# A change to a kernel

A Trainium2 kernel in raw Bass. Each change is traced through the code before it is run; then its result is given, and at the end why.

## The inputs

From the reference program:

~~~python
kernel_name = 'mk_flamingo_gated_d2_seqx_r8_0a5cc0'
~~~

The reference program's inputs, by name, type and shape:

~~~text
x: float32 [16, 64, 512]
ctx_4096: float32 [16, 64, 512]
mask_BxSxS2_ff0: float32 [16, 64, 64]
g_xattn: float32 [2]
g_ffn: float32 [2]
L0_xattn_wq: float32 [512, 4096]
L0_xattn_wk: float32 [512, 1024]
L0_xattn_wv: float32 [512, 1024]
L0_xattn_wo: float32 [4096, 512]
L0_ffn_Wg: float32 [1376, 512]
L0_ffn_Wu: float32 [1376, 512]
L0_ffn_Wd: float32 [512, 1376]
L1_xattn_Wq: float32 [64, 64]
L1_xattn_bq: float32 [64]
L1_xattn_Wk: float32 [64, 64]
L1_xattn_bk: float32 [64]
L1_xattn_Wv: float32 [64, 64]
L1_xattn_bv: float32 [64]
L1_ffn_W_base: float32 [512, 512]
L1_ffn_b_base: float32 [512]
L1_ffn_lora_A: float32 [16, 8, 512]
L1_ffn_lora_B: float32 [16, 512, 8]
L1_ffn_router_W: float32 [16, 512]
L1_ffn_router_b: float32 [16]
L1_ffn_domain_prior: float32 [16]
L1_ffn_active: int32 [4]
~~~

## The kernel

This version passes the check below. Parts that the changes do not touch are left out, as marked.

~~~python
from contextlib import ExitStack
import numpy as np
import concourse.bass as bass
from concourse import mybir
ALU = mybir.AluOpType
ACT = mybir.ActivationFunctionType
F32 = mybir.dt.float32
F32R = mybir.dt.float32r
BF16 = mybir.dt.bfloat16
I32 = mybir.dt.int32
AX_X = mybir.AxisListType.X
P = 128
B, S, D = 16, 64, 512
NT = B * S // P
DC = D // P
HQ, HKV, DH = 32, 8, 128
NPAIR = HQ // 2
UNITS = 2
UT = NT // UNITS
HALF = 512
EPS = 1e-5
# ... lines 22 to 24 left out
FGROUPS = [(0, 512), (512, 512), (1024, F - 1024)]
# ... lines 26 to 31 left out
def f32(ap):
    return ap.bitcast(F32)
# ... lines 34 to 44 left out
    def sb(self, name, shape, dt=F32, stack=None):
        return (stack or self.stack).enter_context(self.nc.sbuf_tensor(name, shape, dt))
    def ps(self, name, shape, dt=F32, stack=None):
        return (stack or self.stack).enter_context(self.nc.psum_tensor(name, shape, dt))
    def sem(self, name):
        return self.stack.enter_context(self.nc.semaphore(name))
def mm3(pe, out, a_hi, a_lo, b_hi, b_lo, first, last):
    pe.matmul(out, a_hi, b_hi, start=first, stop=False)
    pe.matmul(out, a_hi, b_lo, start=False, stop=False)
    return pe.matmul(out, a_lo, b_hi, start=False, stop=last)
def attention_block(cx, K, x_dram, ctx_dram, mask_dram, wq_dram, wk_dram, wv_dram, wo_dram, trig_dram,
                    ffn_dram):
    nc = cx.nc
    with ExitStack() as st:
        def sb(name, shape, dt=F32):
            return cx.sb(name, shape, dt, st)
# ... lines 61 to 63 left out
        wkv_raw = [area.take(f"wkv_raw{i}", [P, DC, DH]) for i in range(2)]
# ... lines 65 to 69 left out
        trig = sb("trig", [P, 2, S])
        wq_raw = sb("wq_raw", [P, 2, DC, 2 * DH])
        wq_hi = [sb(f"wq_hi{i}", [P, DC, 2 * DH], F32R) for i in range(2)]
        wq_lo = [sb(f"wq_lo{i}", [P, DC, 2 * DH], F32R) for i in range(2)]
        wo_raw = sb("wo_raw", [P, 2, 2, D])
        wo_hi = [sb(f"wo_hi{i}", [P, 2, D], F32R) for i in range(2)]
        wo_lo = [sb(f"wo_lo{i}", [P, 2, D], F32R) for i in range(2)]
# ... lines 77 to 79 left out
        vT = sb("vT", [P, HALF])
        v_nat = sb("v_nat", [P, NT, DH])
        rope_cos = sb("rope_cos", [P, 2, HALF])
        rope_swap = sb("rope_swap", [P, 2, HALF])
        prob = [sb(f"prob{i}", [P, UT, 2, S]) for i in range(2)]
        row_max = sb("row_max", [P, 2, 2 * UT])
        row_inv = sb("row_inv", [P, 2, 2 * UT])
# ... lines 87 to 94 stand in the diff
        stats = sb("stats", [P, NT, 6])
        meanvar = sb("meanvar", [P, NT, 2])
        rstd = sb("rstd", [P, NT])
        var_eps = sb("var_eps", [P, NT])
        bank = [cx.ps(f"bank{i}", [P, HALF], F32, st) for i in range(8)]
        proj, score, trans, av, wo_ps = bank[0:2], bank[2], bank[3], bank[4:6], bank[6:8]
        transB = [trans[:, q * 2 * P:(q + 1) * 2 * P].bitcast(BF16).rearrange("p (c n) -> p c n", c=DC) for q in range(2)]
        sem = cx.sem
        s_ctx_in = [sem(f"s_ctx_in{i}") for i in range(4)]
        s_x_in = [sem(f"s_x_in{i}") for i in range(4)]
        s_const_in = sem("s_const_in")
        s_wq_in = [sem(f"s_wq_in{i}") for i in range(2)]
        s_wo_in = [sem(f"s_wo_in{i}") for i in range(2)]
        s_wkv_in = [sem(f"s_wkv_in{i}") for i in range(2)]
        s_trig_in = sem("s_trig_in")
# ... lines 110 to 120 stand in the diff
        s_proj_read = sem("s_proj_read")
        s_vT = sem("s_vT")
        s_v = sem("s_v")
# ... lines 124 to 141 left out
        PIECES = [("w", w, r, 0, D, P if r < FT - 1 else FL) for w in range(2) for r in range(FT)]
# ... lines 143 to 150 left out
        def column(p):
            kind, w, r = PIECES[p][:3]
# ... lines 153 to 158 left out
        FIRST = [("k", 0), ("v", 0), ("k", 1), ("v", 1), ("q", 0, 0), ("q", 1, 0), ("q", 0, 1), ("q", 1, 1),
                 ("Q", 0, 0), ("Q", 1, 0), ("Q", 0, 1), ("Q", 1, 1)]
        LATER = [("k", 0), ("q", 0, 0), ("q", 1, 0), ("k", 1), ("q", 0, 1), ("q", 1, 1), ("v", 0),
                 ("Q", 0, 0), ("Q", 1, 0), ("v", 1), ("Q", 0, 1), ("Q", 1, 1)]
# ... lines 163 to 179 stand in the diff
                return g, 0
            if g > 0 and (jp, u) == (0, 1):
                return g, 1
            return None
        def next_unit(jp, u):
            return (jp, u + 1) if u < UNITS - 1 else (1 - jp, 0)
        def run_groups(body):
            for g in range(HKV):
                body(g, g == HKV - 1)
        def run_slots(slot):
            for g in range(HKV):
                for s in slots(g, g == HKV - 1):
                    slot(g, g == HKV - 1, *s)
        NQP = 2
        block = st.enter_context(nc.Block())
        @block.sync
        def _(sp):
# ... lines 197 to 202 left out
            def load_wq(j, par):
                sp.dma_start(wq_raw[:, par], wq_v[:, :, bass.ds(j * 2 * DH, 2 * DH)]).then_inc(s_wq_in[par], 16)
            def load_wo(j, par):
                sp.dma_start(wo_raw[:, par], wo_v[:, bass.ds(j * 2, 2), :]).then_inc(s_wo_in[par], 16)
            def load_wkv(g, which):
                src = (wk_v, wv_v)[which][:, :, bass.ds(g * DH, DH)]
                sp.dma_start(wkv_raw[which][:, :, :], src).then_inc(s_wkv_in[which], 16)
            def load_ctx(i):
                sp.dma_start(ctx_nat[i // 2][:, 2 * (i % 2):2 * (i % 2) + 2, :], ctx_v[:, 2 * i:2 * i + 2, :]
                             ).then_inc(s_ctx_in[i], 16)
            def load_x(i):
# ... lines 214 to 223 stand in the diff
            load_wq(1, 1)
            load_wo(0, 0)
# ... lines 226 to 234 stand in the diff
                    else:
                        sp.wait_ge(s_p_quant, n_quant(p - 3) + 1)
                src = ffn_dram[w][r * P:r * P + rows, lo:lo + n]
                sp.dma_start(w_raw[p % 3][0:rows, 0:n], src).then_inc(s_p_in[p % 3], 16)
            def store_piece(p):
                kind, w, r, lo, n, rows = PIECES[p]
                if kind == "max":
# ... lines 242 to 244 left out
                if kind == "w":
# ... lines 246 to 248 left out
                k, kl, c0, cols = n // P, n % P, lo // P, slice(r * P, (r + 1) * P)
                sp.dma_start(K.T_dram[2][:, c0:c0 + k, cols], w_out[q % 2][:, 0:k, :]).then_inc(s_p_out[q % 2], 16)
                if kl:
                    sp.dma_start(K.T_dram[2][0:kl, c0 + k, cols], w_out[q % 2][0:kl, k, :]
                                 ).then_inc(s_p_out[q % 2], 16)
            def next_weights(m, u):
                g, jp = m // 2, m % 2
                if jp == 1 and u == 0 and g + 2 < HKV:
                    sp.wait_ge(s_wkv_lo, 2 * g + 4)
# ... lines 258 to 275 stand in the diff
                if (p := piece_at(V + 1)) is not None and p > 0:
                    load_piece(p)
                if (p := piece_at(V - 3)) is not None:
# ... lines 279 to 292 left out
            sp.wait_ge(s_proj, NI * (HKV - 1) + pos_of(HKV - 1, "v", 1) + 1)
# ... lines 294 to 298 left out
            sp.wait_ge(s_proj, NI * HKV)
            sp.wait_ge(s_p_row, 5 * 16)
            for dst, src in zip(K.W.row + [K.W.row_d], K.scale_dram):
                sp.dma_start(dst[:, :], src.partition_broadcast(P)).then_inc(K.s_w_in, 16)
            load_base(sp, K.raw1, K.a)
        @block.tensor
        def _(pe):
            pe.wait_ge(K.s_ident, 2)
            def transpose_tile(n):
                t = n % NT
                if n < NT:
                    pe.wait_ge(s_ctx_in[t // 2], 16)
# ... lines 311 to 330 stand in the diff
                    hf, w = ITEMS[G][pos][1], int(kind == "v")
                    wh, wl, ah, al = wkv_hi[w], wkv_lo[w], ctxT_hi, ctxT_lo
                    cols = slice(0, DH)
                else:
                    h, hf = ITEMS[G][pos][1:]
# ... lines 336 to 346 stand in the diff
                pe.wait_ge(s_rope, 2 * NR * G + 2 * max(ridx(G, pos_of(G, *i)) for i in need) + 2)
                if U > 0:
                    pe.wait_ge(s_soft, 5 * (U - 1) + 1)
                for n in range(2 * UT):
                    b = 2 * UT * u + n
                    mm = pe.matmul(score[:, n * S:(n + 1) * S], q_rope[jp][:, b], k_rope[:, b * S:(b + 1) * S],
                                   start=True, stop=True)
                mm.then_inc(s_score, 1)
            def v_transpose(G, hf, out):
                pos = pos_of(G, "v", hf)
                pe.wait_ge(s_proj_read, NI * G + pos + 1)
                for tl in range(UT):
                    mm = pe.transpose(out[:, tl * P:(tl + 1) * P], vT[:, tl * P:(tl + 1) * P], K.ident[:, :])
                mm.then_inc(s_vT, 1)
# ... lines 361 to 367 stand in the diff
                        pe.wait_ge(s_oT_hi, 2 * U + 2)
                    pe.wait_ge(s_acc, UT * U + tl + 1)
                    for h in range(2):
                        pe.matmul(out, oT_hi[:, tl, h], wo_hi[jp][:, h, :], start=(h == 0), stop=False)
                        pe.matmul(out, oT_hi[:, tl, h], wo_lo[jp][:, h, :], start=False, stop=False)
                    if tl == 0:
                        pe.wait_ge(s_oT_lo, 2 * U + 2)
                    for h in range(2):
                        mm = pe.matmul(out, oT_lo[:, tl, h], wo_hi[jp][:, h, :], start=False, stop=(h == 1))
                    mm.then_inc(s_wo, 1)
            def weight_transposes(p):
                if p is None or PIECES[p][0] == "max":
# ... lines 380 to 386 left out
                    mm = pe.transpose(transB[q % 2][0:wd, c, 0:rows], w_quant[q % 2][0:rows, c * P:c * P + wd],
                                      K.ident_b[0:rows, 0:rows])
                mm.then_inc(s_p_T, 1)
# ... lines 390 to 399 stand in the diff
            for n in range(UT + 2, NT):
                transpose_tile(n)
# ... lines 402 to 423 stand in the diff
                    output(U - 1)
                if (v := v_of_slot(g, jp, u)) is not None:
                    v_transpose(*v, proj[pos_of(v[0], "v", v[1]) % 2])
# ... lines 427 to 429 left out
                for tl in range(UT):
                    mm = pe.transpose(trans[:, tl * P:(tl + 1) * P], prob[u][:, tl], K.ident[:, :])
                mm.then_inc(s_probT, 1)
                if U < 2 * NPAIR - 1:
                    score_unit(g if (jp, u) != (1, UNITS - 1) else g + 1, *next_unit(jp, u))
# ... lines 435 to 453 left out
        def _(act):
            def wq_piece(par, nth, c):
                if c == 0:
                    act.wait_ge(s_wq_in[par], 16 * (nth + 1))
                act.copy(wq_hi[par][:, 2 * c:2 * c + 2, :], wq_raw[:, par, 2 * c:2 * c + 2, :]).then_inc(s_wq_hi, 1)
            def wo_piece(par, nth, c):
                if c == 0:
                    act.wait_ge(s_wo_in[par], 16 * (nth + 1))
                act.copy(wo_hi[par][:, c, :], wo_raw[:, par, c, :]).then_inc(s_wo_hi, 1)
            def wkv_piece(G, which):
                act.wait_ge(s_wkv_in[which], 16 * (G + 1))
                act.copy(wkv_hi[which][:, :, :], wkv_raw[which][:, :, :]).then_inc(s_wkv_hi, 1)
            def hi_tile(n):
                t = n % NT
                dst = ctxT_hi if n < NT else xnT_hi
                act.wait_ge(s_tr, n + 1)
                act.copy(dst[:, :, t * P:(t + 1) * P], bank[4 + n % 4][:, :].rearrange("p (c t) -> p c t", c=DC)
                         ).then_inc(s_tr_hi, 1)
            def evacuate(G, pos):
                bankp, stream = proj[pos % 2], NI * G + pos
                if ITEMS[G][pos][0] == "v":
                    act.wait_ge(s_proj, stream + 1)
                    act.copy(vT[:, :], bankp[:, :]).then_inc(s_proj_read, 1)
                else:
                    r = NR * G + ridx(G, pos)
                    act.wait_ge(s_cos, r + 1)
                    if r >= 2:
                        act.wait_ge(s_rope, 2 * r - 2)
                    rp = r % 2
                    act.copy(rope_swap[0:64, rp, :], bankp[64:128, :])
                    act.copy(rope_swap[64:128, rp, :], bankp[0:64, :]).then_inc(s_proj_read, 1)
            def v_copy(G, hf, src):
                act.wait_ge(s_vT, 2 * G + hf + 1)
                act.copy(v_nat[:, UT * hf:UT * hf + UT, :], src[:, :].rearrange("p (t d) -> p t d", t=UT)).then_inc(s_v, 1)
            def exp_unit(U):
                act.wait_ge(s_soft, 5 * U + 3)
                act.activation(prob[U % 2][:, :, :, :], prob[U % 2][:, :, :, :], ACT.Exp).then_inc(s_exp, 1)
# ... lines 491 to 535 stand in the diff
                    return
                act.wait_ge(s_p_scale, column(p) + 1)
                if kind == "d":
                    act.wait_ge(s_p_in[p % 3], 16 * (p // 3 + 1))
                raw = w_raw[p % 3][0:rows, 0:n]
                act.activation(raw, raw, ACT.Copy, bias=MAGIC, scale=w_inv[0:rows, column(p):column(p) + 1]
                               ).then_inc(s_p_shift, 1)
            def evict(p):
                kind, w, r, lo, n, rows = PIECES[p]
                if kind == "max":
# ... lines 546 to 555 left out
            def body(g, last):
                for jp, u, U, items in slots(g, last):
# ... lines 558 to 566 left out
                    act.copy(probT[:, :, :], trans[:, :].rearrange("p (t n) -> p t n", t=UT)).then_inc(s_probT_sb, 1)
# ... lines 568 to 581 left out
                    if (p := piece_at(2 * U - 1)) is not None:
                        evict(p)
                    for G, pos in items[1:]:
                        evacuate(G, pos)
            run_groups(body)
        @block.vector
        def _(dve):
            def lo_tile(n):
                t = n % NT
                hi, lo = (ctxT_hi, ctxT_lo) if n < NT else (xnT_hi, xnT_lo)
                dve.wait_ge(s_tr_hi, n + 1)
# ... lines 593 to 618 stand in the diff
                rp = r % 2
                dve.wait_ge(s_proj, NI * G + pos + 1)
                if r >= 2:
                    dve.wait_ge(s_rope, 2 * r - 2)
                dve.tensor_tensor(out=rope_cos[:, rp, :].rearrange("p (b s) -> p b s", s=S),
                                  in0=proj[pos % 2][:, :].rearrange("p (b s) -> p b s", s=S),
                                  in1=cos_b, op=ALU.mult).then_inc(s_cos, 1)
            def soft_first(U):
# ... lines 627 to 636 left out
                dve.tensor_tensor(out=pr, in0=pr, in1=row_max[:, u, :].unsqueeze(2).to_broadcast([P, n, S]),
                                  op=ALU.subtract).then_inc(s_soft, 1)
            def soft_sum(U):
# ... lines 640 to 642 left out
                dve.tensor_reduce(out=row_max[:, u, :], in_=pr, op=ALU.add, axis=AX_X).then_inc(s_soft, 1)
                dve.wait_ge(s_soft, 5 * U + 4)
                dve.reciprocal(row_inv[:, u, :], row_max[:, u, :]).then_inc(s_soft, 1)
            def accumulate(T, t):
# ... lines 647 to 671 stand in the diff
                kind, w, r, lo, n, rows = PIECES[p]
                if kind == "d":
                    return
                v, j = n_small(p), lo // HALF
                dve.wait_ge(s_p_in[p % 3], 16 * (p // 3 + 1))
                dve.tensor_reduce(out=w_amax[0:rows, j:j + 1], in_=w_raw[p % 3][0:rows, 0:n], op=ALU.max, axis=AX_X,
                                  apply_absolute_value=True).then_inc(s_p_amax, 1)
                v += 1
                if kind == "max":
                    if lo + n < F:
# ... lines 682 to 693 left out
            def to_int(p):
                kind, w, r, lo, n, rows = PIECES[p]
# ... lines 696 to 703 left out
            def slot(g, last, jp, u, U, items):
# ... lines 705 to 715 left out
                for par in range(2):
                    dve.tensor_tensor(out=oT_lo[:, :, :, par, :],
                                      in0=av[par][:, :].rearrange("p (t h q) -> p t h q", t=UT, h=2),
                                      in1=f32(oT_hi[:, :, :, par, :]), op=ALU.subtract).then_inc(s_oT_lo, 1)
# ... lines 720 to 734 left out
            for t in range(UT):
                dve.wait_ge(s_acc, UT * (2 * NPAIR - 2) + t + 3)
                dve.bn_stats(K.stats[:, t, :], K.x[:, t, :]).then_inc(s_x_stat, 1)
            for t in range(UT):
                dve.wait_ge(s_x_stat, t + 1)
                dve.bn_aggr(K.meanvar[:, t, :], K.stats[:, t, :]).then_inc(s_x_stat, 1)
            dve.wait_ge(s_x_stat, 2 * UT)
            dve.tensor_scalar(K.var_eps[:, 0:UT], K.meanvar[:, 0:UT, 1], EPS, None, ALU.add).then_inc(s_x_stat, 1)
# ... lines 743 to 745 left out
        def _(pool):
            def lo_piece(hi, lo, raw, s_hi, s_lo, value):
                pool.wait_ge(s_hi, value)
# ... lines 749 to 758 stand in the diff
                         2 * G + which + 1)
            def rotate(G, pos):
                it, r = ITEMS[G][pos], NR * G + ridx(G, pos)
                rp = r % 2
                sw = rope_swap[:, rp, :].rearrange("p (b s) -> p b s", s=S)
                pool.wait_ge(s_proj_read, NI * G + pos + 1)
                pool.tensor_tensor(out=sw, in0=sw, in1=sin_b, op=ALU.mult).then_inc(s_rope, 1)
                pool.wait_ge(s_rope, 2 * r + 1)
                if it[0] == "k":
                    dst = k_rope[:, it[1] * HALF:(it[1] + 1) * HALF].rearrange("p (b s) -> p b s", s=S)
                else:
                    dst = q_rope[int(it[0] == "Q")][:, it[2] * HALF // S:(it[2] + 1) * HALF // S, it[1], :]
                pool.tensor_tensor(out=dst, in0=rope_cos[:, rp, :].rearrange("p (b s) -> p b s", s=S), in1=sw,
                                   op=ALU.add
                                   ).then_inc(s_rope, 1)
            def normalise(U):
                u, n = U % 2, 2 * UT
                pr = prob[u][:, :, :, :].rearrange("p t b k -> p (t b) k")
                pool.wait_ge(s_soft, 5 * U + 5)
                pool.tensor_tensor(out=pr, in0=pr, in1=row_inv[:, u, :].unsqueeze(2).to_broadcast([P, n, S]),
# ... lines 779 to 785 stand in the diff
            pool.memset(K.ident[:, :], 0.0).then_inc(K.s_ident, 1)
            pool.wait_ge(K.s_ident, 1)
# ... lines 788 to 791 left out
            pool.memset(K.minus_half[:, :], -0.5).then_inc(K.s_ident, 1)
            pool.memset(K.log_eps[:, :], LOG_EPS).then_inc(K.s_ident, 1)
# ... lines 794 to 815 stand in the diff
                        wq_piece(jp, 2 * g + jp + 2, u)
                    if not last and jp == 0:
                        wkv_piece(g + 1, u)
                    if U < 2 * NPAIR - 1:
                        normalise(U + 1)
                    for k, (G, pos) in enumerate(items):
                        if ITEMS[G][pos][0] != "v":
                            rotate(G, pos)
                        if k == 0 and not (last and jp == 1):
                            wo_piece(1 - jp, 2 * g + jp + 1, u)
# ... lines 826 to 841 left out
    R, sb = Raw1(), area.take
# ... lines 843 to 851 left out
def load_block1(sp, W, R, a):
    def load(dst, src):
        sp.dma_start(dst, src).then_inc(R.s_in, 16)
# ... lines 855 to 870 left out
def tail_block(cx, K, W, W1, R, ctx_dram, out_dram):
    nc = cx.nc
    with ExitStack() as st:
        def sb(name, shape, dt=F32):
            return cx.sb(name, shape, dt, st)
# ... lines 876 to 896 left out
        base_hi, base_lo = (sb(f"l1_base_{n}", [P, DC, D], F32R) for n in ("hi", "lo"))
        low_hi, low_lo = (sb(f"l1_low_{n}", [P, DC, NLOW], F32R) for n in ("hi", "lo"))
# ... lines 899 to 910 left out
        stats, meanvar = sb("b_stats", [P, NT, 6]), sb("b_meanvar", [P, NT, 2])
        var_eps, rstd = sb("b_var_eps", [P, NT]), sb("b_rstd", [P, NT])
        xn = sb("b_xn", [P, D])
# ... lines 914 to 934 left out
        sem = cx.sem
# ... lines 936 to 958 left out
        s_stat, s_rstd, s_xn = sem("s_b_stat"), sem("s_b_rstd"), sem("s_b_xn")
# ... lines 960 to 970 left out
        def after(eng, s, value):
            if value > 0:
                eng.wait_ge(s, value)
        def bank_free(pe, *uses):
            for t, s, value in uses:
                if ok(t):
                    pe.wait_ge(s, value)
# ... lines 978 to 980 left out
        def _(pe):
# ... lines 982 to 986 left out
            def gate_mm(t, n):
                lo, w = FGROUPS[n]
# ... lines 989 to 995 left out
            def up_mm(t, n):
                lo, w = FGROUPS[n]
# ... lines 998 to 1023 left out
            def v_item(t):
                pe.wait_ge(s_xn, t + 1)
# ... lines 1026 to 1050 left out
            def attend(t, tb):
# ... lines 1052 to 1057 left out
                cols = slice(tb * P, (tb + 1) * P)
# ... lines 1059 to 1213 left out
        def _(dve):
            def front(t):
# ... lines 1216 to 1219 left out
                dve.tensor_scalar(f_xn[:, :], K.x[:, t, :], K.meanvar[:, t, 0:1], K.rstd[:, t:t + 1],
                                  ALU.subtract, ALU.mult).then_inc(s_f_xn, 1)
# ... lines 1222 to 1229 left out
                dve.tensor_scalar(x_half[i][:, :], x_scale[i][:, :], 0.5, None, ALU.mult).then_inc(s_front, 1)
            def scale_gate(t, n):
# ... lines 1232 to 1238 left out
                dve.scalar_tensor_tensor(out=gate[m % 2][:, 0:w], in0=gate_ps[:, 0:w], scalar=x_scale[t % 2][:, :],
                                         in1=W.row[0][:, lo:lo + w], op0=ALU.mult, op1=ALU.mult).then_inc(s_gate, 1)
            def scale_up(t, n):
# ... lines 1242 to 1244 left out
                dve.scalar_tensor_tensor(out=up[m % 2][:, 0:w], in0=up_ps[:, 0:w], scalar=x_half[t % 2][:, :],
                                         in1=W.row[1][:, lo:lo + w], op0=ALU.mult, op1=ALU.mult).then_inc(s_up, 1)
            def make_h(t, n):
# ... lines 1248 to 1252 left out
                dve.scalar_tensor_tensor(out=h[:, lo:lo + w], in0=tanh[m % 2][:, 0:w], scalar=1.0, in1=up[m % 2][:, 0:w],
                                         op0=ALU.add, op1=ALU.mult).then_inc(s_h, 1)
            def h_scales(t):
# ... lines 1256 to 1264 left out
                dve.tensor_tensor(out=h_gate[i][:, :], in0=h_scale[i][:, :], in1=K.gate[:, 2:3], op=ALU.mult).then_inc(s_hs, 1)
            def output(t):
                dve.wait_ge(s_down, t + 1)
                after(dve, s_add, t)
                dve.scalar_tensor_tensor(out=f_y[:, :], in0=gate_ps[:, :], scalar=h_gate[t % 2][:, :], in1=W.row_d[:, :],
                                         op0=ALU.mult, op1=ALU.mult).then_inc(s_out, 1)
            def statistics(t):
                dve.wait_ge(s_add, t + 1)
                dve.bn_stats(stats[:, t, :], K.x[:, t, :]).then_inc(s_stat, 1)
                dve.wait_ge(s_stat, 3 * t + 1)
                dve.bn_aggr(meanvar[:, t, :], stats[:, t, :]).then_inc(s_stat, 1)
                dve.wait_ge(s_stat, 3 * t + 2)
                dve.tensor_scalar(var_eps[:, t:t + 1], meanvar[:, t, 1:2], EPS, None, ALU.add).then_inc(s_stat, 1)
            def normalise(t):
                dve.wait_ge(s_rstd, t + 1)
                after(dve, s_v_ps, t)
                dve.tensor_scalar(xn[:, :], K.x[:, t, :], meanvar[:, t, 0:1], rstd[:, t:t + 1], ALU.subtract, ALU.mult
                                  ).then_inc(s_xn, 1)
            def lo_qk(t, par):
                dve.wait_ge(s_qk_hi[par], t + 1)
                dve.scalar_tensor_tensor(out=qk_lo[par][:, :], in0=misc_ps[:, :], scalar=W1.bias[:, :], in1=f32(qk_hi[par][:, :]),
                                         op0=ALU.add, op1=ALU.subtract).then_inc(s_qk_lo[par], 1)
            def add_v(t):
                dve.wait_ge(s_v_ps, t + 1)
                after(dve, s_av, 4 * t)
                dve.tensor_tensor(out=v[:, :, :], in0=misc_ps[:, :].rearrange("p (c n) -> p c n", c=DC),
                                  in1=W1.bv_row[:, :].unsqueeze(1).to_broadcast([P, DC, P]), op=ALU.add).then_inc(s_v, 1)
# ... lines 1292 to 1298 left out
            def residual(t):
# ... lines 1300 to 1303 left out
                dve.scalar_tensor_tensor(out=x3[i][:, :], in0=av_ps[:, :], scalar=K.gate[:, 1:2], in1=K.x[:, t, :],
                                         op0=ALU.mult, op1=ALU.add).then_inc(s_x3, 1)
                dve.wait_ge(s_x3, w + 1)
                dve.bn_stats(x3_stats[:, :], x3[i][:, :]).then_inc(s_x3, 1)
# ... lines 1308 to 1311 left out
                dve.tensor_scalar(x3_ve[:, :], x3_mv[:, 1:2], EPS, None, ALU.add).then_inc(s_x3, 1)
# ... lines 1313 to 1317 left out
            def x3_lo(t):
                dve.wait_ge(s_x3T_hi, t + 1)
                dve.tensor_tensor(out=x3T_lo[:, :, :], in0=y_ps[:, :].rearrange("p (c n) -> p c n", c=DC),
                                  in1=f32(x3T_hi[:, :, :]), op=ALU.subtract).then_inc(s_x3T_lo, 1)
            def route(t):
# ... lines 1323 to 1325 left out
                dve.tensor_tensor(out=logit[:, :], in0=y_ps[:, NZ:NLOW], in1=logit_row[:, :], op=ALU.add).then_inc(s_z, 1)
                dve.wait_ge(s_z, w + 1)
                dve.tensor_reduce(out=neg_lmax[:, :], in_=logit[:, :], op=ALU.max, axis=AX_X, negate=True).then_inc(s_z, 1)
            def route_end(t):
# ... lines 1330 to 1333 left out
                dve.tensor_scalar(alpha[:, :], logit[:, :], linv[:, :], None, ALU.mult).then_inc(s_z, 1)
                dve.wait_ge(s_z, w + 4)
                after(dve, s_zT, t)
                dve.tensor_tensor(out=z[:, :, :, :],
# ... lines 1338 to 1340 left out
                                  op=ALU.mult).then_inc(s_z, 1)
# ... lines 1342 to 1347 left out
            def finish(t):
# ... lines 1349 to 1352 left out
                dve.scalar_tensor_tensor(out=result[i][:, :], in0=y_ps[:, :], scalar=K.gate[:, 3:4], in1=x3[i][:, :],
                                         op0=ALU.mult, op1=ALU.add).then_inc(s_res, 1)
            def selection():
# ... lines 1356 to 1361 left out
                dve.tensor_scalar(act_neg[:, :], act_f[:, :], 0.0, float(E_ALL), ALU.is_lt, ALU.mult).then_inc(s_sel, 1)
                dve.wait_ge(s_sel, 4)
                dve.tensor_tensor(out=act_neg[:, :], in0=act_f[:, :], in1=act_neg[:, :], op=ALU.add).then_inc(s_sel, 1)
# ... lines 1365 to 1368 left out
                dve.scalar_tensor_tensor(out=want[:, :, :], in0=act_f[:, :].unsqueeze(2).to_broadcast([P, E_ACT, RANK]),
                                         scalar=float(RANK), in1=rank_f[:, :].unsqueeze(1).to_broadcast([P, E_ACT, RANK]),
                                         op0=ALU.mult, op1=ALU.add).then_inc(s_sel, 1)
# ... lines 1372 to 1377 left out
            def base_low_part(c):
                src = (r_ps[0], r_ps[1], eT_ps, av_ps)[c]
# ... lines 1380 to 1382 left out
            def low_low_part():
                dve.wait_ge(s_w_low_hi, 1)
                dve.tensor_tensor(out=low_lo[:, :, :], in0=y_ps[:, 0:DC * NLOW].rearrange("p (c n) -> p c n", c=DC),
                                  in1=f32(low_hi[:, :, :]), op=ALU.subtract).then_inc(s_w_low_lo, 1)
            def low_b_lo():
                dve.wait_ge(s_w_lowb_hi, 1)
                low = slice(P // 2, P)
                dve.scalar_tensor_tensor(out=low_b[low, :], in0=r_ps[0][low, :], scalar=LORA_SCALING, in1=f32(low_b[low, :]),
                                         op0=ALU.mult, op1=ALU.subtract).then_inc(s_w_lowb_lo, 1)
            def rest_of_weights():
# ... lines 1393 to 1396 left out
                dve.tensor_scalar(W1.base_row[:, :], W1.base_row[:, :], K.gate[:, 3:4], None, ALU.mult).then_inc(s_w_logit, 1)
            def late_statistics():
                for t in range(UT, NT):
                    dve.bn_stats(K.stats[:, t, :], K.x[:, t, :]).then_inc(s_late, 1)
                for k, t in enumerate(range(UT, NT)):
                    dve.wait_ge(s_late, k + 1)
                    dve.bn_aggr(K.meanvar[:, t, :], K.stats[:, t, :]).then_inc(s_late, 1)
                dve.wait_ge(s_late, 2 * UT)
                dve.tensor_scalar(K.var_eps[:, UT:NT], K.meanvar[:, UT:NT, 1], EPS, None, ALU.add).then_inc(s_late, 1)
# ... lines 1406 to 1494 left out
        def _(act):
# ... lines 1496 to 1565 left out
            def base_high_part(c):
                src = (r_ps[0], r_ps[1], eT_ps, av_ps)[c]
                act.wait_ge(s_w_baseT, c + 1)
                act.copy(base_hi[:, c, :], src[:, :]).then_inc(s_w_hi, 1)
# ... lines 1570 to 1657 left out
        def _(pool):
# ... lines 1659 to 1663 left out
            def add(t):
                pool.wait_ge(s_out, t + 1)
                pool.tensor_tensor(out=K.x[:, t, :], in0=f_y[:, :], in1=K.x[:, t, :], op=ALU.add).then_inc(s_add, 1)
            def std(t):
                pool.wait_ge(s_stat, 3 * t + 3)
                pool.tensor_tensor(out=rstd[:, t:t + 1], in0=var_eps[:, t:t + 1], in1=K.minus_half[:, 0:1], op=ALU.pow
                                   ).then_inc(s_rstd, 1)
            def weigh(t, n):
                m = NB * t + n
                pool.wait_ge(s_inv, m + 1)
                pool.tensor_tensor(out=e[m % 4][:, :], in0=e[m % 4][:, :], in1=inv_total[:, n:n + 1].to_broadcast([P, D]),
                                   op=ALU.mult).then_inc(s_w, 1)
# ... lines 1676 to 1678 left out
            def add_bias(t):
# ... lines 1680 to 1682 left out
                pool.tensor_tensor(out=x3[t % 2][:, :], in0=x3[t % 2][:, :], in1=W1.base_row[:, :], op=ALU.add).then_inc(s_x3b, 1)
# ... lines 1684 to 1692 left out
            def late_std():
                part = slice(UT, NT)
# ... lines 1695 to 1723 left out
        def _(sp):
# ... lines 1725 to 1730 left out
            def duplicate(t, par):
# ... lines 1732 to 1735 left out
                for dst, src in ((q_stack[i][par][lower, :], qk_hi[par][lower, :]),
# ... lines 1737 to 1740 left out
                    sp.dma_start(f32(dst), f32(src)).then_inc(s_dup[i][par], 16)
# ... lines 1742 to 1761 left out
    K.x = cx.sb("x_res", [P, NT, D])
    K.area_base = nc.sbuf_base
    cx.sb("area", [P, AREA])
    K.T_dram = [nc.dram_tensor(f"w_T_dram{i}", shape, BF16, kind="Internal").ap()
                for i, shape in enumerate([(P, DC, F), (P, DC, F), (P, FT, D)])]
    K.scale_dram = [nc.dram_tensor(f"w_scale_dram{i}", (n,), F32, kind="Internal").ap() for i, n in enumerate((F, F, D))]
    late = Area(nc, K.area_base, 4 * AREA)
    K.W, K.W1 = Keep(), Keep()
    K.W.T = [late.take(f"w_T{i}", [P, DC, F], BF16) for i in range(2)]
    K.W.T_d = late.take("wd_T", [P, FT, D], BF16)
    K.W1.base_row = late.take("l1_base_row", [P, D])
    K.W1.bv_row = late.take("l1_bv_row", [P, P])
    K.W1.bias = late.take("l1_bias", [P, 1])
    K.raw1_off = late.used
    K.raw1 = block1_raw(cx, late)
    K.raw1_end = late.used
    assert late.used <= 4 * (AREA - 2 * DC * B * S)
    late.used = 4 * (AREA - 2 * DC * B * S)
    K.W.row = [late.take(f"w_row{i}", [P, F]) for i in range(2)]
    K.W.row_d = late.take("wd_row", [P, D])
    K.raw1_base_off = late.used
    K.raw1.base = late.take("l1_raw_base", [P, DC, D])
    K.free_off = late.used
    K.s_w_in = cx.sem("s_w_in")
    K.stats, K.meanvar = cx.sb("f_stats", [P, NT, 6]), cx.sb("meanvar_ffn", [P, NT, 2])
    K.var_eps, K.rstd = cx.sb("f_var_eps", [P, NT]), cx.sb("f_rstd", [P, NT])
    K.ident = cx.sb("ident", [P, P])
    K.ident_b = cx.sb("ident_b", [P, P], BF16)
    K.minus_half = cx.sb("minus_half", [P, NT])
    K.log_eps = cx.sb("log_eps", [P, 1])
    K.gate = cx.sb("gate", [P, 4])
    K.s_ident = cx.sem("s_ident")
    K.s_gate_in = cx.sem("s_gate_in")
    K.s_gate = cx.sem("s_gate")
    K.gate_dram = (gx_dram, gf_dram)
def build(nc, a):
    with ExitStack() as stack:
        cx, K = Ctx(nc, stack), Keep()
        K.a = a
# ... lines 1801 to 1817 left out
    for name, value in [*inputs.items(), ("rope_table", rope_table())]:
# ... lines 1819 to 1824 left out
~~~

## The check

Each version is built for the chip and then run in the instruction-level simulator with its race detector on. The run must end, and the outputs must be finite and agree with the reference within bounds. A version can fail by a data race, a semaphore race, a deadlock, NaN or inf, wrong values, a read of memory that it has not written, or a refusal by the build. The simulator fills memory that was never written with NaN and refuses most reads of bytes that still belong to an earlier tile. The race detector takes semaphore waits and drains, with what follows from them, as order. Queue order serves between TensorE's matmuls and transposes, except in the row-tile case below; on another engine it does not order a compute instruction's write after an earlier compute instruction's read, whatever the distance. It also counts as data races, when nothing orders them, two engines on one PSUM bank and 32-partition quadrant, reads included; two matmuls from different row tiles of one tiling mode into one bank and quadrant; and two Pool instructions in which different Q7 cores both read or both write the same 16 partitions, the cores being counted from each operand's start partition. A wait on an engine's compute instruction covers its earlier compute instructions. Most reads of SBUF or PSUM bytes last written under another tensor's name are refused, padding included.

## Change 1, to the kernel above

~~~diff
--- before.py
+++ after.py
@@ -87,8 +87,8 @@
         probT = sb("probT", [P, UT, 2 * S])
         oT_hi = sb("oT_hi", [P, UT, 2, 2, S], F32R)
         oT_lo = sb("oT_lo", [P, UT, 2, 2, S], F32R)
-        xn = [sb(f"xn{i}", [P, D]) for i in range(2)]
-        w_raw = [xn[0], xn[1], sb("w_raw2", [P, D])]
+        xn = [sb(f"xn{i}", [P, D]) for i in range(3)]
+        w_raw = xn
         w_quant = [sb(f"w_quant{i}", [P, D], BF16) for i in range(2)]
         w_out = [sb(f"w_out{i}", [P, DC, P], BF16) for i in range(2)]
         w_amax, w_inv, w_scale = sb("w_amax", [P, NFG + 1]), sb("w_inv", [P, NSCALE]), sb("w_scale", [P, NSCALE])
@@ -110,11 +110,11 @@
         s_tr = sem("s_tr")
         s_tr_hi = sem("s_tr_hi")
         s_tr_lo = sem("s_tr_lo")
-        s_stat = sem("s_stat")
+        s_stat, s_var = sem("s_stat"), sem("s_var")
         s_rstd = sem("s_rstd")
         s_xn = sem("s_xn")
-        s_wq_hi, s_wq_lo = sem("s_wq_hi"), sem("s_wq_lo")
-        s_wo_hi, s_wo_lo = sem("s_wo_hi"), sem("s_wo_lo")
+        s_wq_hi, s_wq_lo = sem("s_wq_hi"), [sem(f"s_wq_lo{i}") for i in range(2)]
+        s_wo_hi, s_wo_lo = sem("s_wo_hi"), [sem(f"s_wo_lo{i}") for i in range(2)]
         s_wkv_hi, s_wkv_lo = sem("s_wkv_hi"), sem("s_wkv_lo")
         s_proj = sem("s_proj")
         s_cos = sem("s_cos")
@@ -163,17 +163,20 @@
         ITEMS = [FIRST] + [LATER] * (HKV - 1)
         NI = len(LATER)
         NR = sum(i[0] != "v" for i in LATER)
-        NLEAD = 8
+        NLEAD = 10
         def ridx(G, pos):
             return sum(i[0] != "v" for i in ITEMS[G][:pos])
         def pos_of(G, *item):
             return ITEMS[G].index(tuple(item))
         SLOT_ITEMS = {(0, 0): [(0, p) for p in (7, 8, 9)], (0, 1): [(0, 10), (0, 11), (1, 0)],
                       (1, 0): [(1, p) for p in (1, 2, 3)], (1, 1): [(1, p) for p in (4, 5, 6)]}
+        FIRST_ITEMS = [[(0, 10)], [(0, 11), (1, 0)]]
         def slots(g, last):
             for jp in range(2):
                 for u in range(UNITS):
-                    ii = [(g + d, p) for d, p in SLOT_ITEMS[jp, u] if g + d < HKV and (g + d > 0 or p >= NLEAD)]
+                    ii = [(g + d, p) for d, p in SLOT_ITEMS[jp, u] if g + d < HKV]
+                    if (g, jp) == (0, 0):
+                        ii = FIRST_ITEMS[u]
                     yield jp, u, 4 * g + 2 * jp + u, ii
         def v_of_slot(g, jp, u):
             if g > 0 and (jp, u) == (0, 0):
@@ -214,10 +217,9 @@
                 sp.dma_start(K.x[:, 2 * i:2 * i + 2, :], x_v[:, 2 * i:2 * i + 2, :]).then_inc(s_x_in[i], 16)
             for i in range(4):
                 load_ctx(i)
-            load_x(0)
-            load_x(1)
+            for i in range(3):
+                load_x(i)
             load_wq(0, 0)
-            load_x(2)
             load_x(3)
             for h in range(2):
                 sp.dma_start(mask[h * S:(h + 1) * S], mask_dram.rearrange("b q k -> q b k")).then_inc(s_const_in, 16)
@@ -226,9 +228,9 @@
             load_wo(1, 1)
             def load_piece(p):
                 kind, w, r, lo, n, rows = PIECES[p]
-                if p < 2:
+                if p < 3:
                     sp.wait_ge(s_tr, 2 * NT)
-                elif p >= 3:
+                else:
                     freed = PIECES[p - 3]
                     if freed[0] == "max":
                         sp.wait_ge(s_p_amax, n_small(p - 3) + 1)
@@ -258,18 +260,18 @@
                     for which in range(2):
                         load_wkv(g + 2, which)
                 if u == 3 and m + 4 < NPAIR:
-                    sp.wait_ge(s_wq_lo, NQP * (m + 3))
+                    sp.wait_ge(s_wq_lo[m % 2], NQP * (m // 2 + 2))
                     load_wq(m + 4, m % 2)
                 if u == 3 and m + 3 < NPAIR:
-                    sp.wait_ge(s_wo_lo, NQP * (m + 2))
+                    sp.wait_ge(s_wo_lo[(m + 1) % 2], NQP * ((m + 1) // 2 + 1))
                     load_wo(m + 3, (m + 3) % 2)
             sp.wait_ge(s_wkv_lo, 2)
             for which in range(2):
                 load_wkv(1, which)
             for j in range(2):
-                sp.wait_ge(s_wq_lo, NQP * (j + 1))
+                sp.wait_ge(s_wq_lo[j], NQP)
                 load_wq(j + 2, j)
-            sp.wait_ge(s_wo_lo, NQP)
+            sp.wait_ge(s_wo_lo[0], NQP)
             load_wo(2, 0)
             load_piece(0)
             for V in range(4 * NPAIR):
@@ -311,20 +313,20 @@
                     src = ctx_nat[t // 4][:, t % 4, :]
                 else:
                     pe.wait_ge(s_xn, t + 1)
-                    src = xn[t % 2][:, :]
+                    src = xn[t % 3][:, :]
                 if n >= UT:
                     pe.wait_ge(s_tr_lo, n - UT + 1)
                 for c in range(DC):
                     mm = pe.transpose(bank[4 + n % 4][:, c * P:(c + 1) * P], src[:, c * P:(c + 1) * P], K.ident[:, :])
                 mm.then_inc(s_tr, 1)
-            def item(G, pos):
+            def item(G, pos, part=None):
                 kind, out, stream = ITEMS[G][pos][0], proj[pos % 2], NI * G + pos
                 if stream >= 2:
                     pe.wait_ge(s_proj_read, stream - 1)
                 if G > 0 and ITEMS[G][pos - 2][0] == "v":
                     pe.wait_ge(s_v, 2 * G + ITEMS[G][pos - 2][1] + 1)
                 if kind in "qQ":
-                    pe.wait_ge(s_wq_lo, NQP * (2 * G + (kind == "Q") + 1))
+                    pe.wait_ge(s_wq_lo[int(kind == "Q")], NQP * (G + 1))
                 else:
                     pe.wait_ge(s_wkv_lo, 2 * G + (1 if kind == "k" else 2))
                 if kind in "kv":
@@ -336,11 +338,13 @@
                     par = int(kind == "Q")
                     wh, wl, ah, al = wq_hi[par], wq_lo[par], xnT_hi, xnT_lo
                     cols = slice(h * DH, (h + 1) * DH)
-                tok = slice(hf * HALF, (hf + 1) * HALF)
+                lo, n = (0, HALF) if part is None else (part * HALF // 2, HALF // 2)
+                tok = slice(hf * HALF + lo, hf * HALF + lo + n)
                 for c in range(DC):
-                    mm = mm3(pe, out[:, :], wh[:, c, cols], wl[:, c, cols], ah[:, c, tok], al[:, c, tok],
+                    mm = mm3(pe, out[:, lo:lo + n], wh[:, c, cols], wl[:, c, cols], ah[:, c, tok], al[:, c, tok],
                              c == 0, c == DC - 1)
-                mm.then_inc(s_proj, 1)
+                if part != 0:
+                    mm.then_inc(s_proj, 1)
             def score_unit(G, jp, u):
                 U = 4 * G + 2 * jp + u
                 need = [("q", 1, u), ("k", u)] if jp == 0 else [("Q", 1, u)]
@@ -361,7 +365,7 @@
             def output(U):
                 jp = U // UNITS % 2
                 if U % UNITS == 0:
-                    pe.wait_ge(s_wo_lo, NQP * (U // UNITS + 1))
+                    pe.wait_ge(s_wo_lo[jp], NQP * (U // (2 * UNITS) + 1))
                 for tl in range(UT):
                     out = wo_ps[tl % 2][:, :]
                     if tl == 0:
@@ -390,10 +394,11 @@
             def evicted(p):
                 if p is not None and PIECES[p][0] != "max":
                     pe.wait_ge(s_p_ev, n_quant(p) + 1)
-            for n in range(UT):
-                transpose_tile(n)
-            pe.wait_ge(s_tr_lo, UT)
-            item(0, 0)
+            for part in range(2):
+                for n in range(2):
+                    transpose_tile(2 * part + n)
+                pe.wait_ge(s_tr_lo, 2 * part + 2)
+                item(0, 0, part)
             for n in range(UT, UT + 2):
                 transpose_tile(n)
             item(0, 1)
@@ -402,22 +407,22 @@
             pe.wait_ge(s_tr_lo, NT)
             item(0, 2)
             v_transpose(0, 0, trans)
-            item(0, 3)
             for n in range(NT, NT + UT):
                 transpose_tile(n)
+            item(0, 3)
             pe.wait_ge(s_tr_lo, NT + UT)
             item(0, 4)
             pe.wait_ge(s_v, 1)
             v_transpose(0, 1, trans)
-            for n in range(NT + UT, NT + UT + 2):
-                transpose_tile(n)
             item(0, 5)
-            for n in range(NT + UT + 2, 2 * NT):
+            for n in range(NT + UT, 2 * NT):
                 transpose_tile(n)
             pe.wait_ge(s_tr_lo, 2 * NT)
             item(0, 6)
+            item(0, 7)
             score_unit(0, 0, 0)
-            item(0, 7)
+            item(0, 8)
+            item(0, 9)
             pe.wait_ge(s_v, 2)
             def slot(g, last, jp, u, U, items):
                 if U > 0:
@@ -491,45 +496,41 @@
             def load(dst, src, s):
                 act.dma_start(dst, src).then_inc(s, 16)
             load(wkv_raw[0][:, :, :], wk_dram.rearrange("(c p) n -> p c n", p=P)[:, :, 0:DH], s_wkv_in[0])
+            load(wkv_raw[1][:, :, :], wv_dram.rearrange("(c p) n -> p c n", p=P)[:, :, 0:DH], s_wkv_in[1])
+            load(trig[:, :, :], trig_dram, s_trig_in)
             for k in range(2):
                 load(K.gate[:, 2 * k:2 * k + 2], K.gate_dram[k].partition_broadcast(P), K.s_gate_in)
-            load(trig[:, :, :], trig_dram, s_trig_in)
-            load(wkv_raw[1][:, :, :], wv_dram.rearrange("(c p) n -> p c n", p=P)[:, :, 0:DH], s_wkv_in[1])
+            wkv_piece(0, 0)
+            for n in range(UT):
+                hi_tile(n)
+            wkv_piece(0, 1)
+            for n in range(UT, NT):
+                hi_tile(n)
             act.wait_ge(K.s_gate_in, 32)
             act.activation(K.gate[:, :], K.gate[:, :], ACT.Tanh).then_inc(K.s_gate, 1)
-            hi_tile(0)
-            hi_tile(1)
-            wkv_piece(0, 0)
-            hi_tile(2)
-            hi_tile(3)
-            wkv_piece(0, 1)
-            hi_tile(4)
-            hi_tile(5)
             evacuate(0, 0)
-            hi_tile(6)
-            hi_tile(7)
             evacuate(0, 1)
-            evacuate(0, 2)
-            v_copy(0, 0, trans)
             for c in range(NQP):
                 wq_piece(0, 0, c)
-            evacuate(0, 3)
+            v_copy(0, 0, trans)
             for n in range(NT, NT + UT):
                 hi_tile(n)
+            evacuate(0, 2)
+            evacuate(0, 3)
+            for c in range(NQP):
+                wq_piece(1, 0, c)
             evacuate(0, 4)
             v_copy(0, 1, trans)
-            for n in range(NT + UT, NT + UT + 2):
+            for n in range(NT + UT, 2 * NT):
                 hi_tile(n)
             evacuate(0, 5)
-            for n in range(NT + UT + 2, 2 * NT):
-                hi_tile(n)
-            for c in range(NQP):
-                wq_piece(1, 0, c)
-            evacuate(0, 6)
-            exp_unit(0)
             for c in range(NQP):
                 wo_piece(0, 0, c)
+            evacuate(0, 6)
             evacuate(0, 7)
+            exp_unit(0)
+            evacuate(0, 8)
+            evacuate(0, 9)
             def shift(p):
                 kind, w, r, lo, n, rows = PIECES[p]
                 if kind == "max":
@@ -593,26 +594,25 @@
                 dve.tensor_tensor(out=lo[:, :, t * P:(t + 1) * P],
                                   in0=bank[4 + n % 4][:, :].rearrange("p (c t) -> p c t", c=DC),
                                   in1=f32(hi[:, :, t * P:(t + 1) * P]), op=ALU.subtract).then_inc(s_tr_lo, 1)
-            def statistics(tiles, done):
-                for t in tiles:
-                    dve.wait_ge(s_x_in[t // 2], 16)
-                    dve.bn_stats(stats[:, t, :], K.x[:, t, :]).then_inc(s_stat, 1)
+            def bn(t):
+                dve.wait_ge(s_x_in[t // 2], 16)
+                dve.bn_stats(stats[:, t, :], K.x[:, t, :]).then_inc(s_stat, 1)
+            def aggregate(tiles, done):
                 for k, t in enumerate(tiles):
-                    dve.wait_ge(s_stat, done + k + 1)
+                    dve.wait_ge(s_stat, t + 1 + (UT + 1 if t >= UT + 2 else 0))
                     dve.bn_aggr(meanvar[:, t, :], stats[:, t, :]).then_inc(s_stat, 1)
-                dve.wait_ge(s_stat, done + 2 * len(tiles))
+                dve.wait_ge(s_stat, done)
                 part = slice(tiles[0], tiles[-1] + 1)
-                dve.tensor_scalar(var_eps[:, part], meanvar[:, part, 1], EPS, None, ALU.add).then_inc(s_stat, 1)
-            def normalise_tiles(tiles):
-                for t in tiles:
-                    dve.wait_ge(s_rstd, t // UT + 1)
-                    if t >= 2:
-                        dve.wait_ge(s_tr, NT + t - 1)
-                    dve.tensor_scalar(xn[t % 2][:, :], K.x[:, t, :], meanvar[:, t, 0:1], rstd[:, t:t + 1],
-                                      ALU.subtract, ALU.mult).then_inc(s_xn, 1)
-                    if t > tiles[0]:
-                        lo_tile(NT + t - 1)
-                lo_tile(NT + tiles[-1])
+                dve.tensor_scalar(var_eps[:, part], meanvar[:, part, 1], EPS, None, ALU.add).then_inc(s_var, 1)
+            def normalise_tile(t):
+                dve.wait_ge(s_rstd, t // UT + 1)
+                if t >= 3:
+                    dve.wait_ge(s_tr, NT + t - 2)
+                dve.tensor_scalar(xn[t % 3][:, :], K.x[:, t, :], meanvar[:, t, 0:1], rstd[:, t:t + 1],
+                                  ALU.subtract, ALU.mult).then_inc(s_xn, 1)
+            def split(raw, hi, lo, s_hi, s_lo, value):
+                dve.wait_ge(s_hi, value)
+                dve.tensor_tensor(out=lo, in0=raw, in1=f32(hi), op=ALU.subtract).then_inc(s_lo, 1)
             cos_b = trig[:, 0, :].unsqueeze(1).to_broadcast([P, HALF // S, S])
             def times_cos(G, pos):
                 r = NR * G + ridx(G, pos)
@@ -647,25 +647,44 @@
                 dve.wait_ge(s_wo, T + 1)
                 dve.scalar_tensor_tensor(out=K.x[:, t, :], in0=wo_ps[t % 2][:, :], scalar=K.gate[:, 0:1],
                                          in1=K.x[:, t, :], op0=ALU.mult, op1=ALU.add).then_inc(s_acc, 1)
-            for n in range(UT + 2):
+            for n in range(NT):
                 lo_tile(n)
             dve.wait_ge(s_trig_in, 16)
             times_cos(0, 0)
-            for n in range(UT + 2, NT):
-                lo_tile(n)
-            statistics(range(0, UT), 0)
+            for t in range(UT):
+                bn(t)
+            aggregate(range(0, UT), 2 * UT)
+            for t in range(UT, UT + 2):
+                bn(t)
+            for t in range(3):
+                normalise_tile(t)
             times_cos(0, 2)
-            normalise_tiles(range(0, UT))
-            statistics(range(UT, NT), 2 * UT + 1)
+            normalise_tile(3)
+            for t in range(UT):
+                lo_tile(NT + t)
+            for t in range(UT + 2, NT):
+                bn(t)
+            aggregate(range(UT, NT), 2 * NT)
             times_cos(0, 4)
-            normalise_tiles(range(UT, UT + 2))
+            for t in range(UT, UT + 3):
+                normalise_tile(t)
             times_cos(0, 5)
-            normalise_tiles(range(UT + 2, NT))
+            lo_tile(NT + UT)
+            normalise_tile(NT - 1)
+            for t in range(UT + 1, NT):
+                lo_tile(NT + t)
+            for c in range(NQP):
+                part = slice(2 * c, 2 * c + 2)
+                split(wq_raw[:, 1, part, :], wq_hi[1][:, part, :], wq_lo[1][:, part, :], s_wq_hi, s_wq_lo[1], NQP + c + 1)
             times_cos(0, 6)
+            for c in range(NQP):
+                split(wo_raw[:, 0, c, :], wo_hi[0][:, c, :], wo_lo[0][:, c, :], s_wo_hi, s_wo_lo[0], c + 1)
+            times_cos(0, 7)
             dve.wait_ge(s_const_in, 32)
             soft_first(0)
+            times_cos(0, 8)
             soft_sum(0)
-            times_cos(0, 7)
+            times_cos(0, 9)
             dve.wait_ge(K.s_gate, 1)
             dve.sem_inc(s_acc, 2)
             def find_scale(p):
@@ -749,10 +768,10 @@
                 pool.tensor_tensor(out=lo, in0=raw, in1=f32(hi), op=ALU.subtract).then_inc(s_lo, 1)
             def wq_piece(par, j, c):
                 part = slice(2 * c, 2 * c + 2)
-                lo_piece(wq_hi[par][:, part, :], wq_lo[par][:, part, :], wq_raw[:, par, part, :], s_wq_hi, s_wq_lo,
+                lo_piece(wq_hi[par][:, part, :], wq_lo[par][:, part, :], wq_raw[:, par, part, :], s_wq_hi, s_wq_lo[par],
                          NQP * j + c + 1)
             def wo_piece(par, j, c):
-                lo_piece(wo_hi[par][:, c, :], wo_lo[par][:, c, :], wo_raw[:, par, c, :], s_wo_hi, s_wo_lo,
+                lo_piece(wo_hi[par][:, c, :], wo_lo[par][:, c, :], wo_raw[:, par, c, :], s_wo_hi, s_wo_lo[par],
                          NQP * j + c + 1)
             def wkv_piece(G, which):
                 lo_piece(wkv_hi[which][:, :, :], wkv_lo[which][:, :, :], wkv_raw[which][:, :, :], s_wkv_hi, s_wkv_lo,
@@ -779,7 +798,7 @@
                                    op=ALU.mult).then_inc(s_prob, 1)
             def inverse_std(half):
                 part = slice(half * UT, (half + 1) * UT)
-                pool.wait_ge(s_stat, (half + 1) * (2 * UT + 1))
+                pool.wait_ge(s_var, half + 1)
                 pool.tensor_tensor(out=rstd[:, part], in0=var_eps[:, part], in1=K.minus_half[:, part], op=ALU.pow
                                    ).then_inc(s_rstd, 1)
             sin_b = trig[:, 1, :].unsqueeze(1).to_broadcast([P, HALF // S, S])
@@ -794,22 +813,18 @@
             for which in range(2):
                 wkv_piece(0, which)
             pool.wait_ge(K.s_ident, 5)
+            inverse_std(0)
+            for c in range(NQP):
+                wq_piece(0, 0, c)
             pool.wait_ge(s_trig_in, 16)
             rotate(0, 0)
-            inverse_std(0)
             rotate(0, 2)
-            for c in range(NQP):
-                wq_piece(0, 0, c)
             inverse_std(1)
-            rotate(0, 4)
-            rotate(0, 5)
-            for c in range(NQP):
-                wq_piece(1, 1, c)
-            rotate(0, 6)
+            for pos in (4, 5, 6, 7):
+                rotate(0, pos)
             normalise(0)
-            for c in range(NQP):
-                wo_piece(0, 0, c)
-            rotate(0, 7)
+            for pos in (8, 9):
+                rotate(0, pos)
             def body(g, last):
                 for jp, u, U, items in slots(g, last):
                     if not last:
~~~

### Trace

1. Hunks in order:
 - `xn` grows to three tensors and `w_raw = xn`.
 - `s_var` is added; `s_wq_lo` and `s_wo_lo` become pairs by parity.
 - `NLEAD` is 10 and `FIRST_ITEMS` is added.
 - SP: x loads are reordered, `p < 3` waits on `s_tr`, and weight waits go by parity.
 - PE: `t % 3`, `item(..., part)`, new prologue order.
 - ACT: new prologue order.
 - DVE: `bn`, `aggregate`, `normalise_tile`, `split`, new prologue.
 - Pool: parity semaphores, `s_var`, new prologue.

2. Space and names. `w_raw2` [P, D] is replaced by `xn2` [P, D], so bytes are equal. Piece 2 now lands in `xn[2]`, last read by PE transposes. `load_piece` for p = 0, 1, 2 waits `s_tr >= 2*NT` = 16, which covers every transpose. For p = 3 the else branch waits on piece 0's reader. Closed.

3. Ring of `xn`. For t = 3, `wait_ge(s_tr, NT + t - 2)` is 9, the transpose of tile 0. For t = 7 it is 13, tile 4, the last user of slot 1. Both name the right reader.

4. Is `aggregate` waiting on enough? `s_stat` values: bn 0..3 give 1..4, and aggr 0..3 wait 1..4 and give 5..8. The `done` value 8 is right. bn 4, 5 give 9, 10; bn 6, 7 give 11, 12. Then aggr t = 4 waits 5 and t = 5 waits 6, both met long before and naming neither bn. t = 6 waits 12, t = 7 waits 13, last value 16 = `2 * NT`.
 So `stats[:, 4]` needs another order. DVE issues bn 4 and bn 5, then `normalise_tile(0)` (`s_xn` 1). PE waits `s_xn`, raising `s_tr` to 9; ACT `hi_tile(8)` waits it, raising `s_tr_hi` to 9; DVE `lo_tile(NT)` waits `s_tr_hi >= 9`. That wait stands before `aggregate(range(UT, NT), ...)`. It covers `normalise_tile(0)` and everything earlier on DVE, bn 4 and 5 included. The too-small numbers are harmless.

5. `s_var` rises to 1 and 2; `inverse_std(half)` waits half + 1. `normalise_tile` waits `s_rstd`, which carries `meanvar` as well.

6. Split item (0,0). Part 0 writes columns 0:256 of `proj[0]` from tokens 0..255, tiles 0 and 1, after `s_tr_lo >= 2`. Part 1 writes 256:512 after `s_tr_lo >= 4`. Does part 1's `start` damage part 0? The Trainium skill's PSUM page says it clears bits over the bank, not data; part 0's group has already finished and nothing accumulates there again. `s_proj` is raised once, after part 1, so no reader comes between. Count kept.

7. Parity counts. PE for index 2G + par waits `2*(G+1)` on its own semaphore. SP for m = 0, u = 3 waited for index 2; now parity 0, count 4, the same. For m = 5, the wo wait is index 6: parity 0, `2*(3+1)` = 8, right. PE `output` at U = 6, jp = 1, waits `2*(1+1)` = 4, index 3, right.

8. Mixed incrementers. `s_wq_lo[1]` gets 1, 2 from DVE and 3, 4 from Pool. Can Pool's come early? Pool needs `s_wq_hi` for j = 3, which needs ACT's second wait on `s_wq_in[1]`; SP issues that load after `s_wq_lo[1] >= 2`. Ordered. `s_wo_lo[0]` has the same chain through `load_wo(2, 0)`. `s_wq_hi` order on ACT is par 0 (1, 2), par 1 (3, 4); DVE waits 3 and 4. The same chains protect raw and hi against overwriting while DVE reads. For `wq_lo[1]`, ACT copies the new hi after evacuating the old items, and Pool waits for that hi. The split operands are SBUF fp32/F32R, like those of `lo_tile`, legal on DVE.

9. Deadlock, first half. ACT does wkv 0, hi 0..3, wkv 1, hi 4..7. PE transposes 0..7 need only `s_tr_lo`, and items 0 and 1 need no `s_proj_read`. DVE does lo 0..7, then cos(0,0). ACT evacuates 0 and 1. PE item 2 needs `s_proj_read` 1, v_transpose needs 2. DVE normalises 0..2 after Pool's `inverse_std(0)`, which depends on `s_var` and earlier Pool work. cos(0,2) needs item 2, already issuable. `normalise_tile(3)` needs `s_tr` 9; PE is there. ACT hi 8..11 precede evacuation 2, and PE item 3 needs only `s_proj_read` 2. Flows.

10. Middle. PE item 4 needs `s_tr_lo` 12, `s_proj_read` 3, `s_wq_lo[0]` 2; Pool's pieces precede `rotate(0, 0)` and need ACT's early hi. cos(0,4) has r = 2 and needs `s_rope` 2. Normalising 4..6 needs `s_rstd` 2, after `rotate(0, 2)` and evacuation 2. Item 5 needs `s_proj_read` 4. cos(0,5) comes before `lo_tile(12)`, and item 5 is issued before transpose 12, so they match. Transpose 15 needs `s_xn` 8, from `normalise_tile(7)` after lo 12, while ACT sits in hi 12..15. No cycle. vT is overwritten by evacuation 3 only after `v_copy(0,0)` waited on `s_vT`; trans is rewritten after `s_v` 1.

11. End of prologue. Item 6 needs `s_proj_read` 5; cos(0,6) needs `s_rope` 6 from `rotate(0,4)`. Item 7 needs evacuation 5. `score_unit(0,0,0)` waits `s_rope` 8, rotate of pos 5. `soft_first` follows cos(0,7). Then cos(0,8) needs `s_proj` 9 and `s_rope` 10; item 8 needs evacuation 6 and `s_wq_lo[1]` 2, both earlier. ACT is in `exp_unit(0)`, released by `soft_first`. `soft_sum` then frees Pool's `normalise(0)`; cos(0,9) needs `s_rope` 12, rotate of 7, issued before it. Ends with `s_cos` 8.

12. Slots. Lead covers 0..9, slot 0 takes 10, slot 1 takes 11 and (1,0); nothing is lost or doubled. Score at U = 2 needs pos 9, `s_rope` 16; at U = 3 pos 11, value 20, issued in slot 1. ACT and DVE slot bodies are partly left out, and how they treat a one-entry list cannot be read; the printed PE, Pool and ACT lines use `items[1:]` or enumerate.

13. PSUM sharing. ACT evacuates rope items after `s_cos`, and PE rewrites after `s_proj_read`. Banks 4 to 7 go PE, ACT, DVE, PE. The `av` use follows `s_tr_lo >= 16`.

14. Forecast. The riskiest access is `bn_aggr` of tiles 4 and 5, closed by `lo_tile(NT)` waiting on `s_tr_hi`. The remaining doubt is in left-out slot lines and the total of semaphores. A pass is expected.

Verdict before the run: it passes the check (chance of passing: 87 in 100).

### Result

The version passed the check. It also gave the right result on a Trainium2 chip.

## Why change 1 passed

A near version deadlocked:

~~~text
DeadlockException: Deadlock detected!
simulate(): machine quiescent with 20 timeline(s) still parked — deadlock:
  core 0 I-113: parked on SemWait { wait: SyncWait { sync_type: semaphore, id: 133, ant_name: Some("s_wo_lo1"), wait_mode: sem_ge_imm, wait_value: Some(2), wait_reg: None }, receive_overhead_ns: 0 }
  core 0 I-4082: parked on SemWait { wait: SyncWait { sync_type: semaphore, id: 137, ant_name: Some("s_cos"), wait_mode: sem_ge_imm, wait_value: Some(13), wait_reg: None }, receive_overhead_ns: 4 }
[cut]
~~~

From that version to this one:

~~~diff
--- before.py
+++ after.py
@@ -171,8 +171,11 @@
         SLOT_ITEMS = {(0, 0): [(0, p) for p in (7, 8, 9)], (0, 1): [(0, 10), (0, 11), (1, 0)],
                       (1, 0): [(1, p) for p in (1, 2, 3)], (1, 1): [(1, p) for p in (4, 5, 6)]}
+        FIRST_ITEMS = [[(0, 10)], [(0, 11), (1, 0)]]
         def slots(g, last):
             for jp in range(2):
                 for u in range(UNITS):
-                    ii = [(g + d, p) for d, p in SLOT_ITEMS[jp, u] if g + d < HKV and (g + d > 0 or p >= NLEAD)]
+                    ii = [(g + d, p) for d, p in SLOT_ITEMS[jp, u] if g + d < HKV]
+                    if (g, jp) == (0, 0):
+                        ii = FIRST_ITEMS[u]
                     yield jp, u, 4 * g + 2 * jp + u, ii
         def v_of_slot(g, jp, u):
~~~

The code's rule is that Pool's `wo_piece` rides on the first item of a slot: `for k, (G, pos) in enumerate(items):` and then `if k == 0 and not (last and jp == 1):`. A slot with no items therefore makes no piece.

`NLEAD = 10` moves items 8 and 9 into the prologue. In the near version the filter `g + d > 0 or p >= NLEAD` then empties slot (0, 0), whose entries are 7, 8 and 9. Slot (0, 1) keeps three. Pool skips `wo_piece(1, 1, 0)`, so only the u = 1 piece of index 1 is left and `s_wo_lo[1]` cannot reach 2.

The message shows a wait on `s_wo_lo1` for 2. That is likely SP's `sp.wait_ge(s_wo_lo[(m + 1) % 2], NQP * ((m + 1) // 2 + 1))` at m = 0. PE's `output(2)` needs the same value. The `s_cos` wait for 13 is `r + 1` with r = 12, ACT's `evacuate(1, 2)`. It is likely downstream; its exact path runs through left-out lines.

`FIRST_ITEMS = [[(0, 10)], [(0, 11), (1, 0)]]` gives slot 0 one item, so both pieces are made. The kernel before the change had `NLEAD = 8`, which left 8 and 9 in slot 0.

The trace in hindsight. Step 12 came nearest: it checked that no item is lost, but did not see that an empty list would drop `wo_piece`. Step 14 named `bn_aggr` as riskiest, not this.

False words:
- Step 8, "like those of `lo_tile`": `lo_tile` reads `in0` from a PSUM bank, while `split` reads both inputs from SBUF. The conclusion that the operation is legal stands.
- Step 9, "PE transposes 0..7 need only `s_tr_lo`": they also wait `s_ctx_in[t // 2]` for 16.
- Step 9, "item 3 needs only `s_proj_read` 2": it also waits `s_wkv_lo` for 2.
- Step 12, "the printed PE, Pool and ACT lines": no printed PE slot line walks `items`; only Pool's `enumerate(items)` and ACT's `items[1:]` do.

The other recounted numbers hold. Steps 8 and 12 lean on left-out slot lines. The pass settles the doubts about one-entry lists and semaphore totals.

To carry over. When a schedule change moves work out of a per-slot list, check whether any list becomes empty and what side work hangs on `k == 0`. Then recount the semaphore which that side work raises.
